# A change to a kernel

A Trainium2 kernel in Tile for eight cores. Each change is traced through the code before it is run; then its result is given, and at the end why.

## The inputs

From the reference program:

~~~python
kernel_name = 'mk_early_fusion_d1_tok_img512_r4_9b5503'
~~~

The reference program's inputs, by name, type and shape, before any split over the cores:

~~~text
x: bfloat16 [16, 3, 224, 224]
txt: bfloat16 [16, 128, 128]
L0_tok_W_main: bfloat16 [64, 768]
L0_tok_b_main: bfloat16 [64]
L0_tok_W_sx: bfloat16 [16, 768]
L0_tok_b_sx: bfloat16 [16]
L0_tok_W_sy: bfloat16 [16, 768]
L0_tok_b_sy: bfloat16 [16]
L0_tok_ln_g: bfloat16 [128]
L0_tok_ln_b: bfloat16 [128]
L0_attn_Wq: bfloat16 [128, 128]
L0_attn_Wk: bfloat16 [128, 128]
L0_attn_Wv: bfloat16 [128, 128]
L0_attn_gn_weight: bfloat16 [128]
L0_attn_gn_bias: bfloat16 [128]
L0_ffn_gate_w: bfloat16 [8, 128]
L0_ffn_w1: bfloat16 [8, 512, 128]
L0_ffn_w2: bfloat16 [8, 128, 512]
L0_ffn_w3: bfloat16 [8, 512, 128]
L0_ffn_sw1: bfloat16 [512, 128]
L0_ffn_sw2: bfloat16 [128, 512]
~~~

## The kernel

This version passes the check below.

~~~python
import numpy as np
import concourse.bass as bass
import concourse.tile as tile
from concourse import mybir
from concourse.libnrt import (
    PhysicalAddress,
    get_dma_mask_from_physical,
    logical_to_physical_core_id,
)
DT = mybir.dt
F32, F32R, BF16, FP16 = DT.float32, DT.float32r, DT.bfloat16, DT.float16
ACTF = mybir.ActivationFunctionType
ALU = mybir.AluOpType
AX = mybir.AxisListType
EPS = 1e-5
S = 324
NI = 196
CK = [(0, 98), (98, 98), (196, 128)]
CAP = 128
OVF = 64
NOV = 9
NCK = 8 + (NOV + 1) // 2
NSLOT = CAP * 9
GROUP = [list(range(8))]
_ALL8 = ("core_a", "core_b", "hbm")
def input_shard_spec():
    return {
        "x": (_ALL8, None, None, None),
        "txt": (_ALL8, None, None),
        "L0_ffn_w1": (_ALL8, None, None),
        "L0_ffn_w2": (_ALL8, None, None),
        "L0_ffn_w3": (_ALL8, None, None),
    }
def _tables():
    D = 128
    sv = (np.arange(0, D, 2, dtype=np.float64) + 0.4 * D) / (1.4 * D)
    sc = sv[None] ** (np.arange(S)[:, None] / 512.0)
    fr = 1.0 / 10000.0 ** (np.arange(64) / 64.0)
    ang = np.arange(S)[:, None] * fr[None]
    sin = np.repeat(np.sin(ang) * sc, 2, -1)
    cos = np.repeat(np.cos(ang) * sc, 2, -1)
    sin[:, 0::2] *= -1.0
    dec = np.broadcast_to(0.9 ** np.arange(S)[None, :], (128, S))
    p = np.arange(128)
    ident = np.eye(128)
    vdec = np.stack([0.9 ** -(float(s0) + p) for s0, _ in CK], 1)
    phi = ((p % 64 < 48) & (p % 16 >= 8)).astype(float)[:, None]
    plo = ((p % 64 < 48) & (p % 16 < 8)).astype(float)[:, None]
    even = ((p // 16) % 2 == 0).astype(float)[:, None]
    prow = np.stack([p + 128.0 * k + 1.0 for k in range(NCK)], 1)
    const = np.concatenate([
        8.0 - np.arange(8),
        np.arange(8) * CAP + 1.0,
        CAP + OVF * np.arange(NOV),
        (np.arange(8)[None, :] <= np.arange(8)[:, None]).reshape(-1).astype(float),
        np.arange(NOV),
    ])
    const = np.broadcast_to(const[None, :], (128, const.size))
    valid = np.stack([(p < CK[j % 3][1]).astype(float) for j in range(6)], 1)
    a1 = np.concatenate([phi, plo, even, 1 - even, prow, valid, vdec, const], 1).astype(np.float32)
    a2 = np.concatenate([cos.T, sin.T, dec], 1).astype(np.float32)
    cmask = (p[:, None] <= p[None, :]).astype(float)
    bdiag = (p[:, None] // 16 == p[None, :] // 16).astype(float)
    lstrict = (p[:, None] < p[None, :]).astype(float)
    perm = np.concatenate([np.concatenate([16 * g + np.arange(16), 64 + 16 * g + np.arange(16)]) for g in range(4)])
    b = np.concatenate([ident, bdiag, ident[perm], ident[perm].T, cmask, lstrict], 1).astype(np.float32)
    iota = np.broadcast_to(np.arange(1, NSLOT + 1)[None, :], (128, NSLOT)).astype(np.float16)
    return a1, a2, b, iota, np.eye(128).astype(np.float16)
def kernel(tc, ins, outs):
    import ml_dtypes
    nc = tc.nc
    out = outs[0]
    ta1, ta2, tb, tiota, tid16 = _tables()
    d_a1 = nc.inline_tensor(ta1, name="tab_a1")
    d_a2 = nc.inline_tensor(ta2, name="tab_a2")
    d_b = nc.inline_tensor(tb.astype(ml_dtypes.bfloat16), name="tab_b")
    d_iota = nc.inline_tensor(tiota, name="tab_iota")
    d_id16 = nc.inline_tensor(tid16, name="tab_id16")
    from contextlib import ExitStack
    from itertools import chain
    with ExitStack() as st:
        P = st.enter_context(tc.tile_pool(name="p", bufs=1))
        W2 = st.enter_context(tc.tile_pool(name="w2", bufs=2))
        R = st.enter_context(tc.tile_pool(name="r", bufs=6, space=bass.MemoryType.PSUM))
        FP = st.enter_context(tc.tile_pool(name="fp", bufs=1, space=bass.MemoryType.PSUM))
        est = ExitStack()
        E = est.enter_context(tc.tile_pool(name="e", bufs=1))
        def bank(dtype=F32, n=512):
            return R.tile([128, n], dtype, name="bk", tag="bk")
        st.enter_context(tc.manual_schedule(engines={mybir.EngineType.Activation}))
        fst = ExitStack()
        fst.enter_context(tc.manual_schedule(engines={mybir.EngineType.PE, mybir.EngineType.DVE, mybir.EngineType.Pool}))
        X = E.tile([128, 14, 224], BF16, name="X")
        WN = E.tile([96, 4, 16, 16], BF16, name="WN")
        A1 = P.tile([128, ta1.shape[1]], F32, name="A1")
        A2 = P.tile([128, 3, S], F32, name="A2")
        B_ = P.tile([128, 768], BF16, name="B_")
        IDB, BDIAG, IDP, IDPT, CMASK, LSTR = (B_[:, 128 * i : 128 * i + 128] for i in range(6))
        txt = P.tile([128, 2, 128], BF16, name="txt")
        nc.vector.memset(WN[:, 3, :, :], 0.0)
        def loadx(eng, b, c):
            eng.dma_start(X[64 * b + 16 * c : 64 * b + 16 * c + 16, :, :], ins["x"][b, c].rearrange("(n p) w -> p n w", p=16))
        nc.sync.dma_start(WN[0:64, 0:3], ins["L0_tok_W_main"][:, :].rearrange("o (c p q) -> o c p q", c=3, p=16))
        nc.scalar.dma_start(WN[64:80, 0:3], ins["L0_tok_W_sx"][:, :].rearrange("o (c p q) -> o c p q", c=3, p=16))
        wsy = ins["L0_tok_W_sy"][:, :].rearrange("o (c p q) -> o c p q", c=3, p=16)
        nc.gpsimd.dma_start(WN[80:96, 0:3, 0:8], wsy[:, :, 8:16])
        nc.scalar.dma_start(WN[80:96, 0:3, 8:16], wsy[:, :, 0:8])
        nc.sync.dma_start(B_[:, 0:512], d_b[:, 0:512])
        nc.sync.dma_start(A1[:, 0:4], d_a1[:, 0:4])
        for c in range(3):
            loadx(nc.sync, 0, c)
        nc.scalar.preload_act_table_set("natural_log_exp_and_others")
        loadx(nc.scalar, 1, 0)
        for c in range(1, 3):
            loadx(nc.gpsimd, 1, c)
        nc.sync.dma_start(A1[:, 4:], d_a1[:, 4:])
        nc.gpsimd.dma_start(txt[:], ins["txt"][:, :, :].rearrange("b t d -> t b d"))
        rows5 = E.tile([5, 128], BF16, name="rows5")
        nc.sync.dma_start(rows5[0:1, :].rearrange("o (g x) -> o g x", g=4)[:, :, 0:16], ins["L0_tok_b_main"][:].rearrange("(o g x) -> o g x", o=1, g=4))
        for name, row, lo in [
            ("L0_tok_b_sx", 0, 16),
            ("L0_tok_b_sx", 0, 48),
            ("L0_tok_b_sy", 0, 80),
            ("L0_tok_b_sy", 0, 112),
            ("L0_tok_ln_g", 1, 0),
            ("L0_tok_ln_b", 2, 0),
            ("L0_attn_gn_weight", 3, 0),
            ("L0_attn_gn_bias", 4, 0),
        ]:
            n = ins[name].shape[0]
            nc.sync.dma_start(rows5[row : row + 1, lo : lo + n], ins[name][:].rearrange("(o p) -> o p", o=1))
        nc.sync.dma_start(A2[:], d_a2[:, :].rearrange("p (a s) -> p a s", a=3))
        qkv = P.tile([128, 3, 128], BF16, name="qkv")
        for i, nm in ((1, "L0_attn_Wk"), (0, "L0_attn_Wq"), (2, "L0_attn_Wv")):
            nc.gpsimd.dma_start(qkv[:, i, :], ins[nm][:, :])
        nc.sync.dma_start(B_[:, 512:768], d_b[:, 512:768])
        w1n = E.tile([128, 4, 128], BF16, name="w1n")
        w3n = E.tile([128, 4, 128], BF16, name="w3n")
        w2n = E.tile([128, 512], BF16, name="w2n")
        nc.gpsimd.dma_start(w1n[:], ins["L0_ffn_w1"][0].rearrange("(c p) d -> p c d", p=128))
        nc.gpsimd.dma_start(w3n[:], ins["L0_ffn_w3"][0].rearrange("(c p) d -> p c d", p=128))
        nc.gpsimd.dma_start(w2n[:], ins["L0_ffn_w2"][0])
        gw = P.tile([8, 128], BF16, name="gw")
        nc.sync.dma_start(gw[:], ins["L0_ffn_gate_w"][:, :])
        s1n = E.tile([128, 4, 128], BF16, name="s1n")
        s2n = E.tile([128, 512], BF16, name="s2n")
        nc.sync.dma_start(s1n[:], ins["L0_ffn_sw1"][:, :].rearrange("(c p) d -> p c d", p=128))
        nc.sync.dma_start(s2n[:], ins["L0_ffn_sw2"][:, :])
        iota = P.tile([128, NSLOT], FP16, name="iota")
        nc.sync.dma_start(iota[:], d_iota[:, :])
        id16 = P.tile([128, 128], FP16, name="id16")
        nc.sync.dma_start(id16[:], d_id16[:, :])
        PHI, PLO, EVEN, ODD = (A1[:, i : i + 1] for i in range(4))
        o = 4
        PROW = A1[:, o : o + NCK]
        o += NCK
        VALID = A1[:, o : o + 6]
        VDEC = A1[:, o + 6 : o + 9]
        o += 9
        PRI, BASE = A1[:, o : o + 8], A1[:, o + 8 : o + 16]
        THR = A1[:, o + 16 : o + 16 + NOV]
        o += 16 + NOV
        LE8 = A1[:, o : o + 64].rearrange("p (a b) -> p a b", a=8)
        CNUM = A1[:, o + 64 : o + 64 + NOV]
        zw = P.tile([128, 512], BF16, name="zw")
        nc.vector.memset(zw[:], 0.0)
        ops = [FP.tile([128, 512], F32, name=f"op{b}", tag=f"fp{b}") for b in range(2)]
        def clear(ap, n):
            nc.tensor.matmul(ap[:, 0:n], zw[0:1, 0:128], zw[0:1, 0:n], start=True, stop=False, skip_group_check=True)
        def keep_busy(k, ap=ops[0]):
            for _ in range(k):
                nc.tensor.matmul(ap[:, S:512], zw[:, 0:128], zw[:, S:512], start=False, stop=False, skip_group_check=True)
        for b in range(2):
            clear(ops[b], 512)
        keep_busy(16)
        onesr = P.tile([128, 128], F32R, name="onesr")
        ones32 = P.tile([128, 128], F32, name="ones32")
        nc.vector.memset(ones32[:], 1.0 / 128.0)
        nc.vector.tensor_copy(onesr[:], ones32[:])
        onesb = P.tile([128, 128], BF16, name="onesb")
        nc.vector.memset(onesb[:], 1.0)
        epsc = P.tile([128, 1], F32, name="epsc")
        nc.vector.memset(epsc[:], EPS)
        ID32_, CEN_, CENP_, CENPT_, GCEN_, MT_, CGR_, gavr = (
            P.tile([128, 128], dt, name=nm)
            for nm, dt in (("ID32", F32), ("CEN", F32), ("CENP", F32), ("CENPT", F32), ("GCEN", F32), ("MT", F32), ("CGR", F32), ("gavr", F32R))
        )
        ID32, CEN, CENP, CENPT, GCEN, MT, CGR = ID32_[:], CEN_[:], CENP_[:], CENPT_[:], GCEN_[:], MT_[:], CGR_[:]
        U = E.tile([128, 16, 128], BF16, name="U")
        XS = E.tile([128, 16, 32], BF16, name="XS")
        YS = E.tile([128, 32, 32], BF16, name="YS")
        nc.vector.memset(U[:, 0:8, 16:32], 0.0)
        nc.vector.memset(U[:, 8:16, 48:64], 0.0)
        nc.vector.memset(XS[:], 0.0)
        nc.vector.memset(YS[:], 0.0)
        VX = P.tile([128, 6, 288], F32, name="VX")
        nc.gpsimd.memset(VX[:].rearrange("p a b -> p (a b)"), 0.0)
        class Stream:
            pass
        def mkstream(name, n, nb, b0, s0, chunks):
            s = Stream()
            s.name, s.n, s.nb, s.b0, s.s0, s.chunks = name, n, nb, b0, s0, chunks
            for t, dt in (("HT", F32), ("XH", BF16), ("XL", BF16), ("KN", F32), ("Q", F32), ("QX", F32)):
                setattr(s, t, P.tile([128, 2 * n if t == "QX" else n], dt, name=f"{t}_{name}"))
            return s
        ST = mkstream("t", 256, 2, 0, NI, [(0, 128, 0, 2), (128, 128, 1, 2)])
        SI = [mkstream(f"i{b}", NI, 1, b, 0, [(0, 98, b, 0), (98, 98, b, 1)]) for b in range(2)]
        def rows(s, name, dtype=F32, k=1):
            nm = f"{name}_{'t' if s is ST else 'i'}"
            return W2.tile([128, k * s.n], dtype, name=nm, tag=nm, bufs=1 if s is ST else 2)
        def rstd(dst, var):
            nc.scalar.activation(dst, var, ACTF.Ln, bias=epsc[:])
            nc.scalar.activation(dst, dst, ACTF.Exp, scale=-0.5)
        def var_rstd(s, sq, avg):
            vp = bank()
            nc.tensor.matmul(vp[:, 0 : s.n], avg, sq[:], start=True, stop=True)
            rs = rows(s, "rs")
            rstd(rs[:], vp[:, 0 : s.n])
            return rs
        def normalize(s, sq, v, bc):
            rs = var_rstd(s, sq, onesr[:])
            yield
            x = rows(s, "x")
            if bc is None:
                nc.vector.tensor_tensor(x[:], v, rs[:], ALU.mult)
            else:
                nc.vector.scalar_tensor_tensor(x[:], v, bc, rs[:], ALU.add, ALU.mult)
            nc.vector.tensor_copy(s.XH[:], x[:])
            nc.vector.tensor_tensor(s.XL[:], x[:], s.XH[:], ALU.subtract)
            yield
        def ln_text(s):
            cp = bank()
            nc.tensor.matmul(cp[:, 0 : s.n], CEN, s.HT[:], start=True, stop=True)
            sq = rows(s, "sq", F32R)
            nc.scalar.activation(sq[:], cp[:, 0 : s.n], ACTF.Square)
            yield
            yield from normalize(s, sq, cp[:, 0 : s.n], None)
        def ln_image(s):
            n = s.n
            t = rows(s, "t")
            nc.vector.tensor_scalar(t[:], tk[s.b0][:, 0:n], bias32[:, 0:1], None, ALU.add)
            cp = bank()
            nc.tensor.matmul(cp[:, 0:n], CENP, t[:], start=True, stop=True, skip_group_check=True)
            sq = rows(s, "sq", F32R)
            nc.scalar.activation(sq[:], cp[:, 0:n], ACTF.Square)
            yield
            nc.tensor.matmul(cp[:, n : 2 * n], MT, t[:], start=True, stop=True, skip_group_check=True)
            yield
            rs = var_rstd(s, sq, onesr[:])
            yield
            v = rows(s, "v")
            nc.vector.tensor_tensor(v[:], cp[:, n : 2 * n], rs[:], ALU.mult)
            sq = rows(s, "sq", F32R)
            nc.scalar.activation(sq[:], v[:], ACTF.Square, bias=bias32[:, 5:6])
            yield
            z = rows(s, "z")
            nc.scalar.activation(z[:], cp[:, 0:n], ACTF.Copy, scale=bias32[:, 1:2])
            nc.gpsimd.tensor_tensor(z[:], z[:], rs[:], ALU.mult)
            nc.gpsimd.tensor_scalar(s.HT[:], z[:], 1.0, bias32[:, 2:3], ALU.mult, ALU.add)
            yield
            yield from normalize(s, sq, v[:], bias32[:, 5:6])
        def front(s):
            n = s.n
            cs = A2[:, 0:2, s.s0 : s.s0 + n // s.nb]
            if s.nb == 2:
                cs = cs.unsqueeze(2).to_broadcast([128, 2, 2, 128])
            def split(ap):
                if s.nb == 2:
                    return ap.rearrange("p (a b t) -> p a b t", a=2, b=2)
                return ap.rearrange("p (a t) -> p a t", a=2)
            ab = []
            for i, nm in ((1, "abk"), (0, "abq")):
                pp = bank()
                for a, w in enumerate((qkv[:, i, :], qkvs[:, i, :])):
                    for xx in (s.XH, s.XL):
                        nc.tensor.matmul(pp[:, a * n : a * n + n], w, xx[:], start=(xx is s.XH), stop=(xx is s.XL), skip_group_check=True)
                t = rows(s, nm, k=2)
                nc.vector.tensor_tensor(split(t[:]), split(pp[:, 0 : 2 * n]), cs, ALU.mult)
                ab.append(t)
            abk, abq = ab
            pv = bank()
            for k, (c0, m, b, ci) in enumerate(s.chunks):
                for xx in (s.XH, s.XL):
                    nc.tensor.matmul(pv[0:m, 128 * k : 128 * k + 128], xx[:, c0 : c0 + m], qkv[:, 2, :], start=(xx is s.XH), stop=(xx is s.XL), skip_group_check=True)
            for k, (c0, m, b, ci) in enumerate(s.chunks):
                vt = VX[0:m, 3 * b + ci, :].rearrange("p (r x) -> p r x", r=2)[:, :, 0:128].rearrange("p r (g h) -> p r g h", g=4)[:, :, :, 0:16]
                nc.scalar.activation(vt, pv[0:m, 128 * k : 128 * k + 128].rearrange("p (g r h) -> p r g h", g=4, r=2), ACTF.Copy, scale=VDEC[0:m, ci : ci + 1])
            r = rows(s, "r")
            nc.gpsimd.tensor_tensor(r[:], abq[:, 0:n], abq[:, n : 2 * n], ALU.add)
            yield 3
            kc = bank()
            nc.tensor.matmul(kc[:, 0:n], CGR, abk[:, 0:n], start=True, stop=False)
            nc.tensor.matmul(kc[:, 0:n], CGR, abk[:, n : 2 * n], start=False, stop=True)
            ksq = rows(s, "sq", F32R)
            nc.scalar.activation(ksq[:], kc[:, 0:n], ACTF.Square)
            sg = rows(s, "sg")
            nc.scalar.activation(sg[:], r[:], ACTF.Exp, scale=-1.0)
            nc.vector.tensor_scalar(sg[:], sg[:], 1.0e18, 1.0, ALU.min, ALU.add)
            dec = A2[:, 2, s.s0 : s.s0 + n // s.nb]
            rd = rows(s, "rd")
            if s.nb == 2:
                nc.gpsimd.tensor_tensor(rd[:].rearrange("p (b t) -> p b t", b=2), r[:].rearrange("p (b t) -> p b t", b=2), dec.unsqueeze(1).to_broadcast([128, 2, 128]), ALU.mult)
            else:
                nc.gpsimd.tensor_tensor(rd[:], r[:], dec, ALU.mult)
            yield 4
            krs = var_rstd(s, ksq, gavr[:])
            nc.scalar.activation(sg[:], sg[:], ACTF.Ln)
            nc.scalar.activation(sg[:], sg[:], ACTF.Exp, scale=-1.0)
            yield 5
            nc.vector.scalar_tensor_tensor(s.KN[:], kc[:, 0:n], bias32[:, 3:4], krs[:], ALU.mult, ALU.mult)
            nc.vector.tensor_scalar(s.KN[:], s.KN[:], bias32[:, 4:5], None, ALU.add)
            for par, mask in enumerate((EVEN, ODD)):
                nc.vector.scalar_tensor_tensor(s.QX[:, par * n : par * n + n], rd[:], mask, sg[:], ALU.mult, ALU.mult)
            nc.gpsimd.tensor_tensor(s.Q[:], s.QX[:, 0:n], s.QX[:, n : 2 * n], ALU.add)
            yield 6
        def residual(s, c0, m, b, ci):
            s0 = CK[ci][0]
            for xx in (s.XH, s.XL):
                nc.tensor.matmul(ops[b][:, s0 : s0 + m], IDB, xx[:, c0 : c0 + m], start=False, stop=False, skip_group_check=True)
        def scores(s):
            nm = f"sc_{'t' if s is ST else 'i'}"
            m = s.chunks[0][1]
            sc = W2.tile([128, 4, 4, m], F32, name=nm, tag=nm, bufs=1 if s is ST else 2)
            sps = [bank() for _ in range(4)]
            qx = s.QX[:].rearrange("p (r t) -> p r t", r=2)
            for k, (c0, _, _, _) in enumerate(s.chunks):
                for g in range(4):
                    nc.tensor.matmul(
                        sps[g][0:m, 2 * k * m : 2 * k * m + 2 * m], s.KN[32 * g : 32 * g + 32, c0 : c0 + m], qx[32 * g : 32 * g + 32, :, c0 : c0 + m],
                        start=True, stop=True, skip_group_check=True,
                    )
            return sc, sps
        def mask(s, t, gs):
            sc, sps = t
            m = s.chunks[0][1]
            for g in gs:
                cm = CMASK[0:m, 0:m].unsqueeze(1).to_broadcast([m, 4, m])
                pv = sps[g][0:m, 0 : 4 * m].rearrange("p (k s) -> p k s", k=4)
                if g < 3 or s is ST:
                    nc.vector.tensor_tensor(sc[0:m, g, :, :], pv, cm, ALU.mult)
                else:
                    raw = W2.tile([128, 4, m], F32, name="raw", tag="raw", bufs=1)
                    nc.scalar.copy(raw[0:m], pv)
                    nc.gpsimd.tensor_tensor(sc[0:m, g, :, :], raw[0:m], cm, ALU.mult)
        def attend(t, k, m, b, ci, last):
            sc = t[0]
            s0 = CK[ci][0]
            for par in range(2):
                for g in range(4):
                    nc.tensor.matmul(
                        ops[b][32 * g : 32 * g + 32, s0 : s0 + m],
                        VX[0:m, 3 * b + ci, 128 * par + 32 * g : 128 * par + 32 * g + 32],
                        sc[0:m, g, 2 * k + par, :],
                        start=False, stop=(last and par == 1), skip_group_check=True,
                    )
        def ktrans(b):
            s = SI[b]
            ktp = bank()
            for k in range(2):
                nc.tensor.transpose(ktp[0:98, 128 * k : 128 * k + 128], s.KN[:, 98 * k : 98 * k + 98], ID32)
            kt = rows(s, "kt", k=2)
            nc.scalar.copy(kt[0:98, 0:256], ktp[0:98, 0:256])
            return kt
        def states(b, kt):
            stp = bank()
            def vfull(ci):
                return VX[0:98, 3 * b + ci, :].rearrange("p (r x) -> p r x", r=2)[:, :, 0:128].rearrange("p r (g h) -> p g r h", g=4)[:, :, :, 0:16]
            for k in range(2):
                nc.tensor.matmul(stp[:, 128 * k : 128 * k + 128], kt[0:98, 128 * k : 128 * k + 128], vfull(k), start=True, stop=True)
            ss = W2.tile([128, 2, 128], F32, name="ss", tag="ss")
            nc.vector.tensor_tensor(ss[:], stp[:, 0:256].rearrange("p (k d) -> p k d", k=2), BDIAG.unsqueeze(1).to_broadcast([128, 2, 128]), ALU.mult)
            nc.vector.tensor_tensor(ss[:, 1, :], ss[:, 0, :], ss[:, 1, :], ALU.add)
            return ss
        def cross(ss, s, c0, m, b, ci):
            s0 = CK[ci][0]
            for g in range(4):
                nc.tensor.matmul(
                    ops[b][32 * g : 32 * g + 32, s0 : s0 + m],
                    ss[:, ci - 1, 32 * g : 32 * g + 32],
                    s.Q[:, c0 : c0 + m],
                    start=False, stop=True, skip_group_check=True,
                )
        WQ = E.tile([96, 16, 2, 64], BF16, name="WQ")
        wsrc = WN[:].rearrange("o c p q -> o q (c p)")
        for dup in range(2):
            nc.vector.tensor_copy(WQ[:, 0:8, dup, :], wsrc[:, 0:8, :])
            nc.scalar.copy(WQ[:, 8:16, dup, :], wsrc[:, 8:16, :])
        qkvs = P.tile([128, 2, 128], BF16, name="qkvs")
        for i in (1, 0):
            nc.gpsimd.tensor_copy(qkvs[:, i, 0::2], qkv[:, i, 1::2])
            nc.gpsimd.tensor_copy(qkvs[:, i, 1::2], qkv[:, i, 0::2])
        for k in range(2):
            tp = bank(BF16, 1024)
            tv = tp[:, 0:768].rearrange("p (q o) -> p q o", q=8)
            keep_busy(6)
            for i in range(8):
                nc.tensor.transpose(tv[:, i, :], WQ[:, 8 * k + i, :, :].rearrange("o a b -> o (a b)"), B_[0:96, 0:96])
            sx, sy = tv[:, :, 64:80], tv[:, :, 80:96]
            q0 = 8 * k
            ug = U[:, q0 : q0 + 8, :].rearrange("p q (g x) -> p q g x", g=4)
            nc.vector.tensor_copy(ug[:, :, :, 0:16], tv[:, :, 0:64].rearrange("p q (g x) -> p q g x", g=4))
            if k == 0:
                nc.vector.tensor_copy(U[:, 8:16, 16:32], sx)
            else:
                nc.vector.tensor_copy(U[:, 0:8, 48:64], sx)
            nc.scalar.copy(XS[:, 8 - q0 : 16 - q0, 16:32], sx)
            nc.vector.tensor_scalar(U[:, q0 : q0 + 8, 80:96], sy, PHI, None, ALU.mult)
            nc.vector.tensor_scalar(U[:, q0 : q0 + 8, 112:128], sy, PLO, None, ALU.mult)
            nc.scalar.activation(YS[:, q0 : q0 + 8, 16:32], sy, ACTF.Copy, scale=PLO)
            nc.scalar.activation(YS[:, 16 + q0 : 24 + q0, 16:32], sy, ACTF.Copy, scale=PHI)
            if k == 0:
                for b in range(2):
                    tp = bank()
                    nc.tensor.matmul(tp[:, 0:128], txt[:, b, :], IDB, start=True, stop=True)
                    nc.scalar.copy(ST.HT[:, 128 * b : 128 * b + 128], tp[:, 0:128])
                nc.vector.tensor_scalar(CEN, IDB, -1.0 / 128.0, None, ALU.add)
                nc.vector.tensor_scalar(CENP, IDP, -1.0 / 128.0, None, ALU.add)
                nc.vector.tensor_scalar(CENPT, IDPT, -1.0 / 128.0, None, ALU.add)
                nc.vector.tensor_copy(ID32, IDB)
                nc.vector.tensor_scalar(gavr[:], BDIAG, 1.0 / 16.0, None, ALU.mult)
                nc.vector.scalar_tensor_tensor(CGR, BDIAG, -1.0 / 16.0, IDB, ALU.mult, ALU.add)
        bias32 = P.tile([128, 8], F32, name="bias32")
        lt = ln_text(ST)
        ft = front(ST)
        next(lt)
        keep_busy(4)
        tk = [bank(), bank()]
        def win(b, nh0, nh1, nw0, nw1, q):
            return X[64 * b : 64 * b + 48, nh0:nh1, 16 * nw0 + q : 16 * (nw1 - 1) + q + 1 : 16]
        def tko(b, lo, hi, nh0, nh1, nw0, nw1):
            return tk[b][lo:hi, 0:NI].rearrange("p (n w) -> p n w", n=14)[:, nh0:nh1, nw0:nw1]
        for q in range(16):
            for b in range(2):
                nc.tensor.matmul(tko(b, 0, 128, 0, 14, 0, 14), U[64 * b : 64 * b + 48, q, :], win(b, 0, 14, 0, 14, q), start=(q == 0), stop=False, skip_group_check=True)
        bp = bank()
        nc.tensor.matmul(bp[:, 0:5], rows5[:], B_[0:5, 0:5], start=True, stop=True)
        nc.vector.tensor_copy(bias32[:, 0:5], bp[:, 0:5])
        nc.vector.tensor_scalar(GCEN, CEN, bias32[:, 1:2], None, ALU.mult)
        next(lt)
        for q in range(16):
            if q == 8:
                nc.tensor.matmul(bp[:, 8:136], CENPT, GCEN, start=True, stop=True, skip_group_check=True)
                nc.tensor.matmul(bp[:, 5:6], CEN, bias32[:, 2:3], start=True, stop=True, skip_group_check=True)
                nc.vector.tensor_copy(MT, bp[:, 8:136])
                nc.vector.tensor_copy(bias32[:, 5:6], bp[:, 5:6])
            last = q == 15
            for g, (w, on, inn, ow, iw) in enumerate([
                (XS[:, q, :], (0, 14), (0, 14), (0, 13), (1, 14)),
                (XS[:, (8 + q) % 16, :], (0, 14), (0, 14), (1, 14), (0, 13)),
                (YS[:, q, :], (0, 13), (1, 14), (0, 14), (0, 14)),
                (YS[:, 16 + q, :], (1, 14), (0, 13), (0, 14), (0, 14)),
            ]):
                if g < 2 and q >= 8:
                    continue
                for b in range(2):
                    nc.tensor.matmul(tko(b, 32 * g, 32 * g + 32, *on, *ow), w[64 * b : 64 * b + 48], win(b, *inn, *iw, q + 8 * (g == 1)), start=False, stop=last or (g < 2 and q == 7), skip_group_check=True)
        H2 = [P.tile([128, S], F32, name=f"H2_{b}") for b in range(2)]
        X2 = P.tile([128, 2, S], BF16, name="X2")
        li = [ln_image(s) for s in SI]
        fi = [front(s) for s in SI]
        def step(gens):
            for g in gens:
                next(g)
        step(li)
        step(li)
        next(lt)
        step(li)
        step(li)
        next(ft)
        step(li)
        step(li)
        step(li)
        wmine = E.tile([128, 1536], BF16, name="wmine")
        for g, wsb in enumerate([w1n[:].rearrange("p c d -> p (c d)"), w3n[:].rearrange("p c d -> p (c d)"), w2n[:]]):
            tp = bank(BF16, 1024)
            for c in range(4):
                nc.tensor.transpose(tp[:, 128 * c : 128 * c + 128], wsb[:, 128 * c : 128 * c + 128], IDB)
            nc.vector.tensor_copy(wmine[:, 512 * g : 512 * g + 512], tp[:, 0:512])
        WE = P.tile([128, 8, 1536], BF16, name="WE")
        with tc.collective(replica_groups=GROUP, shared_outs=[WE[:]], sems=1) as cc:
            inc = cc.remote_dma_broadcast_einops(WE[:], wmine[:], remote_sem=cc.sems[0], repeat="R p f -> S p R f")
            cc.wait_inc(cc.sems[0], inc, acquire=[WE[:]])
        step(fi)
        next(ft)
        sw1T = P.tile([128, 512], BF16, name="sw1T")
        sw2T = P.tile([128, 512], BF16, name="sw2T")
        for dst, wsb in ((sw1T, s1n[:].rearrange("p c d -> p (c d)")), (sw2T, s2n[:])):
            tp = bank(BF16, 1024)
            for c in range(4):
                nc.tensor.transpose(tp[:, 128 * c : 128 * c + 128], wsb[:, 128 * c : 128 * c + 128], IDB)
            nc.vector.tensor_copy(dst[:], tp[:, 0:512])
        gsum = P.tile([8, 1], F32, name="gsum")
        gc = P.tile([8, 128], F32, name="gc")
        gT = P.tile([128, 8], F32, name="gT")
        nc.vector.tensor_reduce(gsum[:], gw[:], AX.X, ALU.add)
        nc.vector.tensor_scalar(gsum[:], gsum[:], 1.0 / 128.0, None, ALU.mult)
        nc.vector.tensor_scalar(gc[:], gw[:], gsum[:], None, ALU.subtract)
        est.close()
        L = st.enter_context(tc.tile_pool(name="l", bufs=1, reuse_waits="tile"))
        next(ft)
        step(fi)
        next(ft)
        tp = bank()
        nc.tensor.transpose(tp[:, 0:8], gc[:], ID32[0:8, 0:8])
        nc.vector.tensor_copy(gT[:], tp[:, 0:8])
        sct = scores(ST)
        mask(ST, sct, (0, 1))
        step(fi)
        mask(ST, sct, (2, 3))
        for b in range(2):
            residual(ST, *ST.chunks[b])
            for ch in SI[b].chunks:
                residual(SI[b], *ch)
        step(fi)
        for b in range(2):
            attend(sct, b, 128, b, 2, False)
        sst = [None, None]
        sci = [None, None]
        kts = [None, None]
        sci[0] = scores(SI[0])
        kts[0] = ktrans(0)
        kts[1] = ktrans(1)
        mask(SI[0], sci[0], (3, 0, 1, 2))
        sci[1] = scores(SI[1])
        sst[0] = states(0, kts[0])
        mask(SI[1], sci[1], (3, 0, 1, 2))
        sst[1] = states(1, kts[1])
        for b in range(2):
            s = SI[b]
            attend(sci[b], 0, 98, b, 0, True)
            cross(sst[b], s, *s.chunks[1])
            attend(sci[b], 1, 98, b, 1, True)
            cross(sst[b], ST, *ST.chunks[b])
            nc.vector.scalar_tensor_tensor(H2[b][:, 0:NI], ops[b][:, 0:NI], 0.0, s.HT[:], ALU.max, ALU.add)
            nc.vector.scalar_tensor_tensor(H2[b][:, NI:S], ops[b][:, NI:S], 0.0, ST.HT[:, 128 * b : 128 * b + 128], ALU.max, ALU.add)
        lg = bank()
        x2r = P.tile([128, 6, 128], BF16, name="x2r")
        for j in range(6):
            nc.tensor.matmul(lg[:, 8 * j : 8 * j + 8], H2[j // 3][:, CK[j % 3][0] : CK[j % 3][0] + 128], gT[:], start=True, stop=True)
        def ln2(b):
            cp = bank()
            nc.tensor.matmul(cp[:, 0:S], CEN, H2[b][:], start=True, stop=True)
            sq = W2.tile([128, S], F32R, name="sq2", tag="sq2")
            nc.scalar.activation(sq[:], cp[:, 0:S], ACTF.Square)
            yield
            vp = bank()
            nc.tensor.matmul(vp[:, 0:S], onesr[:], sq[:], start=True, stop=True)
            rs = W2.tile([128, S], F32, name="rs2", tag="rs2")
            rstd(rs[:], vp[:, 0:S])
            yield
            nc.vector.tensor_tensor(X2[:, b, :], cp[:, 0:S], rs[:], ALU.mult)
            yield
            xp = bank(BF16, 1024)
            for ci, (s0, n) in enumerate(CK):
                nc.tensor.transpose(xp[:, 128 * ci : 128 * ci + 128], X2[:, b, s0 : s0 + 128], IDB)
            nc.vector.tensor_copy(x2r[:, 3 * b : 3 * b + 3, :], xp[:, 0:384].rearrange("p (a d) -> p a d", a=3))
        l0, l1 = ln2(0), ln2(1)
        next(l0)
        next(l1)
        keep_busy(4)
        lgv = lg[:, 0:48].rearrange("p (j e) -> p j e", e=8)
        def small(name, shape, dtype=F32):
            return P.tile(shape, dtype, name=name)
        mx = small("mx", [128, 6])
        nc.vector.tensor_reduce(mx[:], lgv, AX.X, ALU.max)
        oh = small("oh", [128, 6, 8])
        nc.vector.tensor_tensor(oh[:], lgv, mx[:].unsqueeze(2).to_broadcast([128, 6, 8]), ALU.is_ge)
        nc.vector.tensor_tensor(oh[:], oh[:], PRI.unsqueeze(1).to_broadcast([128, 6, 8]), ALU.mult)
        nc.vector.tensor_reduce(mx[:], oh[:], AX.X, ALU.max)
        nc.vector.tensor_tensor(mx[:], mx[:], VALID, ALU.mult)
        ohb = small("ohb", [128, 6, 8], BF16)
        nc.vector.tensor_tensor(ohb[:], PRI.unsqueeze(1).to_broadcast([128, 6, 8]), mx[:].unsqueeze(2).to_broadcast([128, 6, 8]), ALU.is_equal)
        next(l0)
        next(l1)
        rk = bank()
        nc.tensor.matmul(rk[:, 0:48], LSTR, ohb[:].rearrange("p j e -> p (j e)"), start=True, stop=False, skip_group_check=True)
        nc.tensor.matmul(rk[:, 48:56], onesb[:], ohb[:, 0, :], start=False, stop=False, skip_group_check=True)
        for j in range(6):
            lo = j + 1 if j else 1
            hi = 7 if j else 6
            nc.tensor.matmul(
                rk[:, 8 * lo : 8 * hi].rearrange("p (j e) -> p j e", e=8),
                onesb[:],
                ohb[:, j : j + 1, :].to_broadcast([128, hi - lo, 8]),
                start=False,
                stop=(j == 5),
                skip_group_check=True,
            )
        rkv = rk[:, 0:48].rearrange("p (j e) -> p j e", e=8)
        ok = small("ok", [128, 6, 8])
        nc.vector.scalar_tensor_tensor(ok[:], rkv, float(CAP), ohb[:], ALU.is_lt, ALU.mult)
        sl = small("sl", [128, 6, 8])
        nc.vector.tensor_tensor(sl[:], rkv, BASE.unsqueeze(1).to_broadcast([128, 6, 8]), ALU.add)
        nc.vector.tensor_tensor(sl[:], sl[:], ok[:], ALU.mult)
        slot = small("slot", [128, 6])
        nc.vector.tensor_reduce(slot[:], sl[:], AX.X, ALU.add)
        rks = small("rks", [128, 56])
        nc.vector.tensor_copy(rks[:], rk[:, 0:56])
        keep_busy(4)
        recv = P.tile([108, 8, 2, 384], BF16, name="recv")
        nc.gpsimd.memset(recv[:].rearrange("p a b c -> p (a b c)").bitcast(F32), 0.0)
        xs = L.tile([128, 8 * CAP], BF16, name="xs")
        PM = [L.tile([128, 8 * CAP], FP16, name=f"PM{j}") for j in range(6)]
        next(l0)
        next(l1)
        nc.scalar.preload_act_table_set("gelu_and_others")
        def onehot_static(j):
            nc.vector.tensor_scalar(PM[j][:], iota[:, 0 : 8 * CAP], slot[:, j : j + 1], None, ALU.is_equal)
        onehot_static(0)
        onehot_static(1)
        for _ in chain(l0, l1):
            pass
        onehot_static(2)
        gt9 = small("gt9", [128, 8, NOV])
        nc.vector.tensor_tensor(gt9[:], rk[:, 48:56].unsqueeze(2).to_broadcast([128, 8, NOV]), THR.unsqueeze(1).to_broadcast([128, 8, NOV]), ALU.is_gt)
        go = small("go", [128, 6, 8])
        nc.vector.scalar_tensor_tensor(go[:], rkv, float(CAP), ohb[:], ALU.is_ge, ALU.mult)
        nov = small("nov", [128, 8])
        nc.vector.tensor_reduce(nov[:], gt9[:], AX.X, ALU.add)
        pr = small("pr", [128, 8, 8])
        nc.vector.tensor_tensor(pr[:], nov[:].unsqueeze(1).to_broadcast([128, 8, 8]), LE8, ALU.mult)
        inc = small("inc", [128, 8])
        nc.vector.tensor_reduce(inc[:], pr[:], AX.X, ALU.add)
        dd = small("dd", [128, 8])
        nc.gpsimd.tensor_tensor(dd[:], inc[:], nov[:], ALU.subtract)
        nc.gpsimd.tensor_scalar(dd[:], dd[:], float(OVF), float(8 * CAP - CAP + 1), ALU.mult, ALU.add)
        so = small("so", [128, 6, 8])
        nc.gpsimd.tensor_tensor(so[:], rks[:, 0:48].rearrange("p (j e) -> p j e", e=8), dd[:].unsqueeze(1).to_broadcast([128, 6, 8]), ALU.add)
        nc.gpsimd.tensor_tensor(so[:], so[:], go[:], ALU.mult)
        for j in range(3, 6):
            onehot_static(j)
        sloto = small("sloto", [128, 6])
        sall = small("sall", [128, 6])
        slb = P.tile([128, 6, 128], FP16, name="slb")
        def overflow_experts():
            nc.vector.tensor_reduce(sloto[:], so[:], AX.X, ALU.add)
            nc.gpsimd.tensor_tensor(sall[:], slot[:], sloto[:], ALU.add)
            nc.gpsimd.tensor_copy(slb[:], sall[:].unsqueeze(2).to_broadcast([128, 6, 128]))
            le = small("le", [1, NOV, 8])
            nc.vector.tensor_tensor(le[:], inc[0:1].unsqueeze(1).to_broadcast([1, NOV, 8]), CNUM[0:1].unsqueeze(2).to_broadcast([1, NOV, 8]), ALU.is_le)
            eid = small("eid", [1, NOV])
            nc.vector.tensor_reduce(eid[:], le[:], AX.X, ALU.add)
            eidi = small("eidi", [1, NOV + 1], DT.int32)
            nc.vector.tensor_scalar(eidi[:, 0:NOV], eid[:], 7.0, None, ALU.min)
            nc.vector.tensor_copy(eidi[:, NOV : NOV + 1], inc[0:1, 7:8])
            return eidi
        eidi = overflow_experts()
        gt = L.tile([128, 4, 2 * S], BF16, name="gt")
        gps = [bank() for _ in range(2)]
        def gather(j):
            for m in range(2):
                nc.tensor.matmul(gps[m][:], x2r[:, j, :], PM[j][:, 512 * m : 512 * m + 512], start=(j == 0), stop=(j == 5))
        def shared_up(c):
            for b in range(2):
                gp = bank()
                nc.tensor.matmul(gp[:, 0:S], sw1T[:, 128 * c : 128 * c + 128], X2[:, b, :], start=True, stop=True)
                nc.scalar.activation(gt[:, c, S * b : S * b + S], gp[:, 0:S], ACTF.Gelu)
        shared_up(0)
        shared_up(1)
        for j in range(4):
            gather(j)
        shared_up(2)
        gather(4)
        gather(5)
        shared_up(3)
        fp = [FP.tile([128, 512], F32, name=f"fq{b}", tag=f"fp{b}") for b in range(2)]
        nc.scalar.preload_act_table_set("silu_and_others")
        for m in range(2):
            nc.vector.tensor_copy(xs[:, 512 * m : 512 * m + 512], gps[m][:])
        def load_weights(c, w):
            e = nc.sync.value_load(eidi[0:1, c : c + 1], min_val=0, max_val=7)
            nc.sync.dma_start(w, WE[:, bass.ds(e, 1), :].rearrange("p a f -> p (a f)"))
        WO = L.tile([128, 2, 1536], BF16, name="WO")
        for k in range(2):
            load_weights(k, WO[:, k, :])
        PMO = L.tile([128, 6, 128], FP16, name="PMO")
        srow = P.tile([128, 2, S], FP16, name="srow")
        PT = L.tile([128, 9, 2 * S], FP16, name="PT")
        def onehot(dst, k):
            nc.vector.tensor_scalar(dst, srow[:].rearrange("p b s -> p (b s)"), PROW[:, k : k + 1], None, ALU.is_equal)
        ys = P.tile([128, 9, 128], BF16, name="ys")
        hTs = {}
        def up(parts):
            hT = W2.tile([128, 4, CAP], BF16, name="hT", tag="hT", bufs=3)
            p1, p3 = bank(), bank()
            for pp, wo in ((p1, 0), (p3, 512)):
                for c in range(4):
                    lo = 128 * c
                    for w, x in parts:
                        nc.tensor.matmul(pp[:, lo : lo + x.shape[1]], w[:, wo + 128 * c : wo + 128 * c + 128], x, start=True, stop=True, skip_group_check=True)
                        lo += x.shape[1]
            sg = W2.tile([128, 4 * CAP], BF16, name="sg", tag="sg")
            nc.scalar.activation(sg[:], p1[:], ACTF.Silu)
            nc.vector.tensor_tensor(hT[:].rearrange("p a s -> p (a s)"), p3[:], sg[:], ALU.mult)
            return hT
        def down(parts, hT, y):
            yp = bank()
            lo = 0
            for w, x in parts:
                m = x.shape[1]
                for c in range(4):
                    nc.tensor.matmul(yp[lo : lo + m, 0:128], hT[:, c, lo : lo + m], w[:, 1024 + 128 * c : 1024 + 128 * c + 128], start=(c == 0), stop=(c == 3), skip_group_check=True)
                lo += m
            nc.scalar.copy(y, yp[:, 0:128])
        def scatter(y, pt):
            for b in range(2):
                nc.tensor.matmul(fp[b][:, 0:S], y, pt[:, S * b : S * b + S], start=False, stop=False, skip_group_check=True)
        def gather_overflow(pmo, xo):
            go = bank()
            for j in range(6):
                nc.tensor.matmul(go[:, 0:128], x2r[:, j, :], pmo[:, j, :], start=(j == 0), stop=(j == 5))
            nc.scalar.copy(xo, go[:, 0:128])
        XO = L.tile([128, 128], BF16, name="XO")
        work = [[(WE[:, e, :], xs[:, CAP * e : CAP * e + CAP])] for e in range(8)]
        work.append([(WO[:, k, :], XO[:, OVF * k : OVF * k + OVF]) for k in range(2)])
        for i in range(11):
            if i < 9:
                hTs[i] = up(work[i])
            if i == 0:
                for b in range(2):
                    rp = bank()
                    for ci, (s0, n) in enumerate(CK):
                        nc.tensor.matmul(rp[:, s0 : s0 + n], slb[0:n, 3 * b + ci, :], id16[0:n, 0:n], start=True, stop=True)
                    nc.scalar.copy(srow[:, b, :], rp[:, 0:S])
            if i == 1:
                for b in range(2):
                    for c in range(4):
                        nc.tensor.matmul(fp[b][:, 0:S], sw2T[:, 128 * c : 128 * c + 128], gt[:, c, S * b : S * b + S], start=(c == 0), stop=False, skip_group_check=True)
            if i == 2:
                for j in range(6):
                    nc.vector.tensor_scalar(PMO[:, j, :], iota[:, 8 * CAP : 9 * CAP], sloto[:, j : j + 1], None, ALU.is_equal)
            if i == 3:
                gather_overflow(PMO, XO[:])
            if 0 < i < 10:
                down(work[i - 1], hTs[i - 1], ys[:, i - 1, :])
                onehot(PT[:, i - 1, :], i - 1)
            if i > 1:
                scatter(ys[:, i - 2, :], PT[:, i - 2, :])
        fst.close()
        EG = mybir.EngineType
        used = nc.values_load(eidi[0:1, NOV : NOV + 1], [EG.PE, EG.Activation, EG.DVE, EG.SP], min_val=0, max_val=NOV)
        with tc.If(used > 2):
            for c in range(1, (NOV + 1) // 2):
                sh = small(f"sh{c}", [128, 6])
                nc.vector.tensor_scalar(sh[:], sloto[:], float(-128 * c), None, ALU.add)
                for j in range(6):
                    nc.vector.tensor_scalar(PMO[:, j, :], iota[:, 8 * CAP : 9 * CAP], sh[:, j : j + 1], None, ALU.is_equal)
                gather_overflow(PMO, XO[:])
                for k in range(2):
                    load_weights(min(2 * c + k, NOV - 1), WO[:, k, :])
                onehot(PT[:, 0, :], 8 + c)
                hT = up(work[8])
                down(work[8], hT, ys[:, 0, :])
                scatter(ys[:, 0, :], PT[:, 0, :])
        fin = [P.tile([108, 3, 128], BF16, name=f"fin{b}") for b in range(2)]
        for b in range(2):
            oT = W2.tile([128, S], BF16, name="oT", tag="oT")
            nc.vector.tensor_tensor(oT[:], fp[b][:, 0:S], H2[b][:], ALU.add)
            tp = bank(BF16, 1024)
            for j in range(3):
                nc.tensor.transpose(tp[0:108, 128 * j : 128 * j + 128], oT[:, j::3], IDB)
            nc.scalar.copy(fin[b][:].rearrange("p j d -> p (j d)"), tp[0:108, 0:384])
        ov = out[:, :, :].rearrange("(r b) (p j) d -> p r b (j d)", b=2, j=3)
        for b in range(2):
            nc.sync.dma_start(ov[:, 0, b, :], fin[b][:].rearrange("p j d -> p (j d)"))
        with tc.collective(replica_groups=GROUP, shared_outs=[recv[:]], sems=2) as cc:
            for arm in tc.SwitchCoreId([mybir.EngineType.Pool]):
                r = arm.logical % 8
                base_l = arm.logical - r
                phys = [logical_to_physical_core_id(base_l + i, arm.node_id_4, trn_type="TRN2") for i in range(8)]
                pa = PhysicalAddress.from_phys(phys[0], node_id=arm.node_id_4)
                if r:
                    m = get_dma_mask_from_physical(arm.pa.phys, phys[0])
                    for b in range(2):
                        cc.remote_dma(recv[:, r, b, :], fin[b][:].rearrange("p j d -> p (j d)"), remote_sem=cc.sems[b], pid=pa.pnc, routing_id=pa.rid, dma_engine_mask=m)
                else:
                    cc.wait_entry_barrier(synchronizes=[recv[:]])
                    tot = sum(bin(get_dma_mask_from_physical(phys[i], phys[0])).count("1") for i in range(1, 8))
                    for b in range(2):
                        cc.wait_inc(cc.sems[b], tot, acquire=[recv[:, :, b, :]])
        for b in range(2):
            nc.sync.dma_start(ov[:, 1:8, b, :], recv[:, 1:8, b, :])
~~~

## The check

Each version is built for the chip and then run in the instruction-level simulator with its race detector on. The run must end, and the outputs must be finite and agree with the reference within bounds. A version can fail by a data race, a semaphore race, a deadlock, NaN or inf, wrong values, a read of memory that it has not written, or a refusal by the build. The simulator fills memory that was never written with NaN and refuses most reads of bytes that still belong to an earlier tile. Tile gives a tile its slot at its first write; tiles of one tag take their slots in the order in which the code first writes them, while other ready work may be reordered; a deadlock over slots is found when the kernel is built.

## Change 1, to the kernel above

~~~diff
--- before.py
+++ after.py
@@ -211,10 +211,10 @@
         def rstd(dst, var):
             nc.scalar.activation(dst, var, ACTF.Ln, bias=epsc[:])
             nc.scalar.activation(dst, dst, ACTF.Exp, scale=-0.5)
-        def var_rstd(s, sq, avg):
+        def var_rstd(s, sq, avg, name="rs"):
             vp = bank()
             nc.tensor.matmul(vp[:, 0 : s.n], avg, sq[:], start=True, stop=True)
-            rs = rows(s, "rs")
+            rs = rows(s, name)
             rstd(rs[:], vp[:, 0 : s.n])
             return rs
         def normalize(s, sq, v, bc):
@@ -246,19 +246,19 @@
             yield
             nc.tensor.matmul(cp[:, n : 2 * n], MT, t[:], start=True, stop=True, skip_group_check=True)
             yield
-            rs = var_rstd(s, sq, onesr[:])
+            rs = var_rstd(s, sq, onesr[:], "rz")
             yield
             v = rows(s, "v")
             nc.vector.tensor_tensor(v[:], cp[:, n : 2 * n], rs[:], ALU.mult)
             sq = rows(s, "sq", F32R)
             nc.scalar.activation(sq[:], v[:], ACTF.Square, bias=bias32[:, 5:6])
             yield
+            yield from normalize(s, sq, v[:], bias32[:, 5:6])
             z = rows(s, "z")
             nc.scalar.activation(z[:], cp[:, 0:n], ACTF.Copy, scale=bias32[:, 1:2])
             nc.gpsimd.tensor_tensor(z[:], z[:], rs[:], ALU.mult)
             nc.gpsimd.tensor_scalar(s.HT[:], z[:], 1.0, bias32[:, 2:3], ALU.mult, ALU.add)
             yield
-            yield from normalize(s, sq, v[:], bias32[:, 5:6])
         def front(s):
             n = s.n
             cs = A2[:, 0:2, s.s0 : s.s0 + n // s.nb]
@@ -309,9 +309,9 @@
             yield 5
             nc.vector.scalar_tensor_tensor(s.KN[:], kc[:, 0:n], bias32[:, 3:4], krs[:], ALU.mult, ALU.mult)
             nc.vector.tensor_scalar(s.KN[:], s.KN[:], bias32[:, 4:5], None, ALU.add)
-            for par, mask in enumerate((EVEN, ODD)):
-                nc.vector.scalar_tensor_tensor(s.QX[:, par * n : par * n + n], rd[:], mask, sg[:], ALU.mult, ALU.mult)
-            nc.gpsimd.tensor_tensor(s.Q[:], s.QX[:, 0:n], s.QX[:, n : 2 * n], ALU.add)
+            nc.vector.tensor_tensor(s.Q[:], rd[:], sg[:], ALU.mult)
+            nc.scalar.activation(s.QX[:, 0:n], s.Q[:], ACTF.Copy, scale=EVEN)
+            nc.gpsimd.tensor_scalar(s.QX[:, n : 2 * n], s.Q[:], ODD, 0.0, ALU.mult, ALU.add)
             yield 6
         def residual(s, c0, m, b, ci):
             s0 = CK[ci][0]
@@ -336,12 +336,12 @@
             for g in gs:
                 cm = CMASK[0:m, 0:m].unsqueeze(1).to_broadcast([m, 4, m])
                 pv = sps[g][0:m, 0 : 4 * m].rearrange("p (k s) -> p k s", k=4)
-                if g < 3 or s is ST:
+                if g < (2 if s is ST else 3):
                     nc.vector.tensor_tensor(sc[0:m, g, :, :], pv, cm, ALU.mult)
                 else:
-                    raw = W2.tile([128, 4, m], F32, name="raw", tag="raw", bufs=1)
-                    nc.scalar.copy(raw[0:m], pv)
-                    nc.gpsimd.tensor_tensor(sc[0:m, g, :, :], raw[0:m], cm, ALU.mult)
+                    raw = W2.tile([128, 4, 128], F32, name="raw", tag="raw", bufs=2)
+                    nc.scalar.copy(raw[0:m, :, 0:m], pv)
+                    nc.gpsimd.tensor_tensor(sc[0:m, g, :, :], raw[0:m, :, 0:m], cm, ALU.mult)
         def attend(t, k, m, b, ci, last):
             sc = t[0]
             s0 = CK[ci][0]
@@ -461,6 +461,7 @@
         def step(gens):
             for g in gens:
                 next(g)
+        keep_busy(10)
         step(li)
         step(li)
         next(lt)
@@ -468,27 +469,39 @@
         step(li)
         next(ft)
         step(li)
+        keep_busy(4)
+        next(ft)
         step(li)
-        step(li)
+        next(ft)
+        keep_busy(10)
+        step(fi)
         wmine = E.tile([128, 1536], BF16, name="wmine")
         for g, wsb in enumerate([w1n[:].rearrange("p c d -> p (c d)"), w3n[:].rearrange("p c d -> p (c d)"), w2n[:]]):
             tp = bank(BF16, 1024)
             for c in range(4):
                 nc.tensor.transpose(tp[:, 128 * c : 128 * c + 128], wsb[:, 128 * c : 128 * c + 128], IDB)
-            nc.vector.tensor_copy(wmine[:, 512 * g : 512 * g + 512], tp[:, 0:512])
+            nc.scalar.copy(wmine[:, 512 * g : 512 * g + 512], tp[:, 0:512])
         WE = P.tile([128, 8, 1536], BF16, name="WE")
         with tc.collective(replica_groups=GROUP, shared_outs=[WE[:]], sems=1) as cc:
             inc = cc.remote_dma_broadcast_einops(WE[:], wmine[:], remote_sem=cc.sems[0], repeat="R p f -> S p R f")
             cc.wait_inc(cc.sems[0], inc, acquire=[WE[:]])
+        next(ft)
         step(fi)
-        next(ft)
+        sct = scores(ST)
+        mask(ST, sct, (2, 3, 0, 1))
+        step(fi)
+        step(li)
+        for b in range(2):
+            residual(ST, *ST.chunks[b])
+            for ch in SI[b].chunks:
+                residual(SI[b], *ch)
         sw1T = P.tile([128, 512], BF16, name="sw1T")
         sw2T = P.tile([128, 512], BF16, name="sw2T")
         for dst, wsb in ((sw1T, s1n[:].rearrange("p c d -> p (c d)")), (sw2T, s2n[:])):
             tp = bank(BF16, 1024)
             for c in range(4):
                 nc.tensor.transpose(tp[:, 128 * c : 128 * c + 128], wsb[:, 128 * c : 128 * c + 128], IDB)
-            nc.vector.tensor_copy(dst[:], tp[:, 0:512])
+            nc.scalar.copy(dst[:], tp[:, 0:512])
         gsum = P.tile([8, 1], F32, name="gsum")
         gc = P.tile([8, 128], F32, name="gc")
         gT = P.tile([128, 8], F32, name="gT")
@@ -497,20 +510,9 @@
         nc.vector.tensor_scalar(gc[:], gw[:], gsum[:], None, ALU.subtract)
         est.close()
         L = st.enter_context(tc.tile_pool(name="l", bufs=1, reuse_waits="tile"))
-        next(ft)
-        step(fi)
-        next(ft)
         tp = bank()
         nc.tensor.transpose(tp[:, 0:8], gc[:], ID32[0:8, 0:8])
         nc.vector.tensor_copy(gT[:], tp[:, 0:8])
-        sct = scores(ST)
-        mask(ST, sct, (0, 1))
-        step(fi)
-        mask(ST, sct, (2, 3))
-        for b in range(2):
-            residual(ST, *ST.chunks[b])
-            for ch in SI[b].chunks:
-                residual(SI[b], *ch)
         step(fi)
         for b in range(2):
             attend(sct, b, 128, b, 2, False)
~~~

### Trace

1. The diff, hunk by hunk.
- `var_rstd` gains `name="rs"`, so the first image call writes a new W2 tag `rz_i` (2 slots of 784 B).
- `ln_image`: the `z` block, the last reader of PSUM bank `cp`, moves behind `yield from normalize(...)`.
- `front`: `s.Q` comes from DVE, `s.QX` halves from ACT (`scale=EVEN`) and Pool (`ODD`).
- `mask`: for ST, groups 2 and 3 now go through `raw`, shape [128,4,128], 2 slots.
- Driver: `keep_busy` calls added; `next(ft)`, `step(fi)`, `step(li)`, `scores(ST)`, `mask` and the residuals reordered. Ring tag `bk` (6 banks) is touched throughout.
- `wmine` and `sw1T/sw2T` evacuation moves from DVE to ACT.

2. `rz`. In the old order `rs` was consumed by `z` before `normalize` asked for another `rs`. Now `z` reads `rs[:]` after `normalize` has written its own. The separate tag gives that value its own two slots, one per image, so it can stay held until the late `nc.gpsimd.tensor_tensor(z[:], z[:], rs[:], ALU.mult)` without taking the slots that the `rs` of `normalize` needs. Closed by `rs = var_rstd(s, sq, onesr[:], "rz")`.

3. Generator trips. `ln_image` yields: 1 after the first Square, 2 after the MT matmul, 3 after `rz`, 4 after the second Square, 5 and 6 inside `normalize`, 7 after `z`. New driver: `step(li)` runs twice, then twice, then once, then once: six before `step(fi)`. XH and XL are written on trip 6, so the first `step(fi)` has its inputs. Trip 7, with `z` and `s.HT`, is the `step(li)` after the third `step(fi)`. `front` has four yields; `ft` gets four `next`, and `fi` four `step`. `s.HT` is first read in the H2 lines, later. Values and counts agree.

4. `front` operands. `Q = rd*sg`, then `QX` is `Q` times a 0/1 mask. The old sum of both halves gave the same `Q`, as EVEN + ODD = 1. ACT Copy with a [P,1] scale and a Pool `tensor_scalar` touch SBUF only, so Pool meets no PSUM. `scores` reads `s.QX` after the resume that writes it: for ST that is the fourth `next(ft)`, placed before `sct = scores(ST)`. No fault here.

5. `mask` operands. `raw` on ACT reads PSUM, and Pool reads SBUF `raw`. Image writes cover `raw[0:m, :, 0:m]` with m = 98, and Pool reads exactly that range. No unwritten read.

6. SBUF. Growth: `rz` 1568 B, `raw` 4096 - 1568 = 2528 B. Late stage totals: pool `p` about 93460 B, `w2` about 73808 B, `l` 39120 B, in all about 206400 B against about 208 KiB. It fits by about 6 KiB. The earlier stage has `e` at about 28 KB instead of `l`, which is smaller.

7. How is ring `bk` allotted: strict rotation or any free slot? In the passing code, counting from `cp0`, the allocations run `cp0, cp1, vp0, vp1`, then K, Q and `pv` of text. `pv` is the sixth after `cp0`, so rotation would make it wait for `z`. ACT has `pv`'s VX copies before `z`, so that would hang. The kernel passes, so a tile takes any released slot. The test is therefore the count of tiles still held at each first write.

8. Banks held in the new order:
- Trip 1 of li: `cp0`, `cp1` taken, last read by `nc.scalar.activation(z[:], cp[:, 0:n], ...)` on trip 7.
- First `next(ft)`: K, Q, `pv` pass through; 5 held at most by these and the two `cp`.
- Trip 5: two `vp`, released by `rstd`.
- Second `next(ft)`: `kc_t` taken, held until KN in the fourth `next(ft)`.
- First `step(fi)`: `cp0`, `cp1`, `kc_t` held, three free for K, Q, `pv`; each is released by work already issued.
- `wmine`: three `tp`, each released by an ACT copy.
- Fourth `next(ft)`: KN reads `kc_t`, which is released.
- Second `step(fi)`: `kc0`, `kc1` taken, held until `nc.vector.scalar_tensor_tensor(s.KN[:], kc[:, 0:n], ...)` in the fourth `step(fi)`.
Held now: `cp0, cp1, kc0, kc1` = 4 of 6.

9. `scores(ST)` then does `sps = [bank() for _ in range(4)]`, and its matmuls write g = 0, 1, 2, 3 in chunk 0. `sps[0]` and `sps[1]` fill slots 5 and 6. `sps[2]` finds none free. Which release could serve it?
- `sps[0]`, `sps[1]`: PE writes them again for k = 1, after `sps[2]`, and DVE reads them only in `mask`. PE is stuck before that.
- `cp0`, `cp1`: the read is ACT's `z`. ACT is in manual order, and ahead of `z` stand the `nc.scalar.copy(raw[0:m, :, 0:m], pv)` of `mask(ST, sct, (2, 3, 0, 1))`, the first needing `sps[2]`.
- `kc0`, `kc1`: KN needs `krs`, made from the `vp` matmul of the third `step(fi)`, which PE has behind `scores`.
Every holder depends on the blocked matmul.

10. Could reordering break the cycle? PE, DVE and Pool are under `fst`'s `manual_schedule` until `fst.close()`, and Activation is under its own to the end, so all four keep the written order. Could the two `FP` banks help? They are another pool with tags `fp0`, `fp1`, holding `ops`. In the old order `z` ran on trip 5, so at `scores(ST)` only `kc0`, `kc1` were held, and 2 + 4 = 6 fitted exactly. Now the demand is 8 against `bufs=6`. The cycle stands.

11. Remaining places. ACT copies of `tp` from BF16 PSUM to SBUF are reads, which the Trainium skill's PSUM page allows at any dtype on ScalarE. Added `keep_busy` calls write columns S:512 of `ops[0]` with zeros, before the residuals or attention use columns below S. `wmine` is written ahead of the collective by the same three iterations. Nothing here is met before step 9.

12. Forecast: the late `z` holds two PSUM banks across `scores(ST)`, where two `kc` banks and four score banks are also needed. This is fixed by the written order on every schedule, so the slot wait should be found as a deadlock at build. No earlier fault of operands or space was found.

Verdict before the run: it deadlocks (chance of passing: 3 in 100).

### Result

The version deadlocked.

~~~text
concourse.bass_interp.DeadlockException: Deadlock detected!
Tile bk_670 (needed by I-674, InstMatmult from kernel.py::328) is waiting for a slot of tag 'bk' (without tag= or offset=, a tile's tag is its name) of pool 'r' (bufs=6); all of that tag's slots are held by bk_465, bk_471, bk_647, bk_657, bk_668, bk_669.
If the tiles on a line above must be live at the same time, raise bufs= for their tag or give some of them another tag.
Core 0, ins I-675, InstMatmult from kernel.py::328 deadlocked waiting for instruction I-674, InstMatmult from kernel.py::328 to start in instruction I-675
Core 0, ins I-676, InstMatmult from kernel.py::328 deadlocked waiting for instruction I-675, InstMatmult from kernel.py::328 to start in instruction I-676
Core 0, ins I-681, InstTensorCopy from kernel.py::343 deadlocked waiting for instruction I-674, InstMatmult from kernel.py::328 to complete in instruction I-681
Core 0, ins I-681, InstTensorCopy from kernel.py::343 deadlocked waiting for instruction I-678, InstMatmult from kernels/t
~~~

## Trying a fix

Step 9 found this: bk_465 and bk_471 are cp0 and cp1, bk_647 and bk_657 kc0 and kc1, bk_668 and bk_669 sps[0] and sps[1]; I-674's bk_670 is sps[2]. The late z must free both cp before scores(ST), leaving 2 + 4 = 6. The message is cut.

~~~diff
--- before.py
+++ after.py
@@ -488,8 +488,8 @@
         next(ft)
         step(fi)
+        step(li)
         sct = scores(ST)
         mask(ST, sct, (2, 3, 0, 1))
         step(fi)
-        step(li)
         for b in range(2):
             residual(ST, *ST.chunks[b])
~~~

The seventh trip issues both z reads before the scores, so only kc0 and kc1 remain held and four score banks fit in bufs=6. The full mask then frees four banks for the third step(fi). Its inputs are ready, and z still follows normalize, with rz intact. No tile is added; the trace's total of about 206400 B stays below about 208 KiB. The main risk is a later fault that the deadlock hid. Chance of passing: 90 in 100.

The patched version passed the check.

The run confirms that the patch cures the deadlock for the check and that no second fault was hidden; the patched version was not run on a chip. It gives up issuing the text scores and `mask` ahead of `z`. "The late z must free both cp before scores(ST)" is too strong: issuing the third and fourth `step(fi)` before `scores(ST)`, with `z` still behind the scores, would free both `kc` and also leave 2 + 4. No other printed place needs the mend.

## Why change 1 failed

A tile waits while all slots of its tag are held, and on engines under `manual_schedule` a reader behind that wait cannot free one; the message gives the slot rule. Before the change, `z` ran on the fifth `step(li)`, so both `cp` banks were free well before `scores(ST)`. That placement protected these lines, since only the two image `kc` banks stood beside the four score banks.

On a chip. The build stops while the instructions are being ordered, so no program exists and nothing reaches a chip.

The trace in hindsight. The forecast was right, and step 9 decided it by naming `sps[2]` as the tile that finds no slot. Step 7 inferred any-free-slot allotment from the passing order, and step 10 took `manual_schedule` to keep the written order; the message agrees with both. The pass of the patched version, which keeps the other edits, closes for the simulator the doubts about operands, `rz` and space in steps 2 to 6, though it tested no hunk alone.

To carry over. When the last reader of a tile is moved later in a written order, count that tag's held slots at each later group allocation, and check whether the reader sits on a queue behind something that needs that allocation.
